# Tokenizer prologue: swapped spread mask built in place on the Pool engine, weight scaling moved to ScalarE, and start-up waits regrouped

A Trainium2 kernel in raw Bass, reviewed for correctness before it was run.

## The reference

~~~python
import numpy as np
import jax
import jax.numpy as jnp
def _softmax(x, axis=-1):
    return jax.nn.softmax(x, axis=axis)
def _gelu(x):
    return jax.nn.gelu(x, approximate=True)
def _silu(x):
    return jax.nn.silu(x)
def _sigmoid(x):
    return jax.nn.sigmoid(x)
def _layernorm(x, axis=-1, eps=1e-05):
    m = jnp.mean(x, axis=axis, keepdims=True)
    v = jnp.var(x, axis=axis, keepdims=True)
    return (x - m) / jnp.sqrt(v + eps)
def _scatter_add(tgt, idx, src, axis=0):
    return tgt.at[idx].add(src)
def _segment_sum(src, seg, n):
    return jax.ops.segment_sum(src, seg, n)
kernel_name = 'mk_vit_tower_d1_tok_img256_r4_248e32'
def setup_inputs(seed: int=0):
    np.random.seed(seed)
    _w = jnp.asarray
    def _rec_inputs():
        import jax
        import jax.numpy as jnp
        _rk = jax.random.key(seed)
        x = -0.000125008 + 0.999885 * jax.random.normal(jax.random.fold_in(_rk, 1), (32, 64, 64, 64), jnp.float32)
        return x
    x = _rec_inputs()
    def _L0_tok_setup():
        import jax, jax.numpy as jnp
        import numpy as np
        B, C, H, W = (32, 64, 64, 64)
        STRIDE, HEADS = (4, 8)
        def _ln(x, w, b):
            mu = x.mean(-1, keepdims=True)
            var = ((x - mu) ** 2).mean(-1, keepdims=True)
            return (x - mu) * jax.lax.rsqrt(var + 1e-05) * w + b
        key = jax.random.key(seed)
        ks = jax.random.split(key, 4)
        return {'features': jax.random.normal(ks[0], (B, C, H, W), dtype=jnp.float32), 'ln_q_w': jnp.ones((C,), jnp.float32), 'ln_q_b': jnp.zeros((C,), jnp.float32), 'Wq': jax.random.normal(ks[1], (C, C), dtype=jnp.float32) * 0.02, 'ln_kv_w': jnp.ones((C,), jnp.float32), 'ln_kv_b': jnp.zeros((C,), jnp.float32), 'Wkv': jax.random.normal(ks[2], (2 * C, C), dtype=jnp.float32) * 0.02, 'proj_w': jax.random.normal(ks[3], (C, C), dtype=jnp.float32) * 0.02, 'proj_b': jnp.zeros((C,), jnp.float32), 'conv_stride': STRIDE, 'num_heads': HEADS}
    _L0_tok_all = _L0_tok_setup()
    _L0_tok_in = {k: v for k, v in _L0_tok_all.items() if k in ('ln_q_w', 'ln_q_b', 'Wq', 'ln_kv_w', 'ln_kv_b', 'Wkv', 'proj_w', 'proj_b')}
    del _L0_tok_all
    def _L0_attn_setup():
        import jax, jax.numpy as jnp
        import numpy as np
        from jax import lax
        def _scan_combine(c1, c2):
            a1, b1 = c1
            a2, b2 = c2
            return (a1 * a2, a2 * b1 + b2)
        key = jax.random.key(seed)
        ks = jax.random.split(key, 6)
        B, L, Cin, N, Cout = (4, 1024, 64, 128, 64)
        s = 0.02
        return {'x': jax.random.normal(ks[0], (B, L, Cin), dtype=jnp.float32), 'Wx': jax.random.normal(ks[1], (Cin, N), dtype=jnp.float32) * s, 'bx': jnp.zeros((N,), dtype=jnp.float32), 'Wbc': jax.random.normal(ks[2], (Cin, 2 * N), dtype=jnp.float32) * s, 'bbc': jnp.zeros((2 * N,), dtype=jnp.float32), 'Wd': jax.random.normal(ks[3], (Cin, N), dtype=jnp.float32) * s, 'bd': jnp.zeros((N,), dtype=jnp.float32), 'Wy': jax.random.normal(ks[4], (N, Cout), dtype=jnp.float32) * s, 'by': jnp.zeros((Cout,), dtype=jnp.float32)}
    _L0_attn_all = _L0_attn_setup()
    _L0_attn_in = {k: v for k, v in _L0_attn_all.items() if k in ('Wx', 'bx', 'Wbc', 'bbc', 'Wd', 'bd', 'Wy', 'by')}
    del _L0_attn_all
    def _L0_ffn_setup():
        import jax, jax.numpy as jnp
        import numpy as np
        INPUT_WIDTH = 64
        DEPTH = 7
        OUTPUT_WIDTH = 64
        N_NODES = 2 ** (DEPTH + 1) - 1
        key = jax.random.key(seed)
        k_x, k_w1, k_w2 = jax.random.split(key, 3)
        init1 = 1.0 / np.sqrt(INPUT_WIDTH)
        x = jax.random.normal(k_x, (2, 256, INPUT_WIDTH), dtype=jnp.float32)
        w1s = jax.random.uniform(k_w1, (N_NODES, INPUT_WIDTH), jnp.float32, -init1, init1)
        b1s = jnp.zeros((N_NODES,), jnp.float32)
        w2s = jax.random.uniform(k_w2, (N_NODES, INPUT_WIDTH, OUTPUT_WIDTH), jnp.float32, -init1, init1)
        b2s = jnp.zeros((N_NODES, OUTPUT_WIDTH), jnp.float32)
        return {'x': x, 'w1s': w1s, 'b1s': b1s, 'w2s': w2s, 'b2s': b2s}
    _L0_ffn_all = _L0_ffn_setup()
    _L0_ffn_in = {k: v for k, v in _L0_ffn_all.items() if k in ('w1s', 'b1s', 'w2s', 'b2s')}
    del _L0_ffn_all
    return {'x': x, 'L0_tok_ln_q_w': _L0_tok_in['ln_q_w'], 'L0_tok_ln_q_b': _L0_tok_in['ln_q_b'], 'L0_tok_Wq': _L0_tok_in['Wq'], 'L0_tok_ln_kv_w': _L0_tok_in['ln_kv_w'], 'L0_tok_ln_kv_b': _L0_tok_in['ln_kv_b'], 'L0_tok_Wkv': _L0_tok_in['Wkv'], 'L0_tok_proj_w': _L0_tok_in['proj_w'], 'L0_tok_proj_b': _L0_tok_in['proj_b'], 'L0_attn_Wx': _L0_attn_in['Wx'], 'L0_attn_bx': _L0_attn_in['bx'], 'L0_attn_Wbc': _L0_attn_in['Wbc'], 'L0_attn_bbc': _L0_attn_in['bbc'], 'L0_attn_Wd': _L0_attn_in['Wd'], 'L0_attn_bd': _L0_attn_in['bd'], 'L0_attn_Wy': _L0_attn_in['Wy'], 'L0_attn_by': _L0_attn_in['by'], 'L0_ffn_w1s': _L0_ffn_in['w1s'], 'L0_ffn_b1s': _L0_ffn_in['b1s'], 'L0_ffn_w2s': _L0_ffn_in['w2s'], 'L0_ffn_b2s': _L0_ffn_in['b2s']}
def reference(x, L0_tok_ln_q_w, L0_tok_ln_q_b, L0_tok_Wq, L0_tok_ln_kv_w, L0_tok_ln_kv_b, L0_tok_Wkv, L0_tok_proj_w, L0_tok_proj_b, L0_attn_Wx, L0_attn_bx, L0_attn_Wbc, L0_attn_bbc, L0_attn_Wd, L0_attn_bd, L0_attn_Wy, L0_attn_by, L0_ffn_w1s, L0_ffn_b1s, L0_ffn_w2s, L0_ffn_b2s):
    import jax
    import jax.numpy as jnp
    def _L0_tok_ref(features, ln_q_w, ln_q_b, Wq, ln_kv_w, ln_kv_b, Wkv, proj_w, proj_b, conv_stride, num_heads):
        import jax, jax.numpy as jnp
        import numpy as np
        B, C, H, W = (32, 64, 64, 64)
        STRIDE, HEADS = (4, 8)
        def _ln(x, w, b):
            mu = x.mean(-1, keepdims=True)
            var = ((x - mu) ** 2).mean(-1, keepdims=True)
            return (x - mu) * jax.lax.rsqrt(var + 1e-05) * w + b
        s = conv_stride
        b, c, hh, ww = features.shape
        h, w = (hh // s, ww // s)
        hw, n, d = (h * w, s * s, c // num_heads)
        scale = c ** (-0.5)
        x = features.reshape(b, c, h, s, w, s)
        reduce_feats = x.mean((3, 5)).reshape(b, c, hw).transpose(0, 2, 1)
        unf = x.transpose(0, 1, 2, 4, 3, 5).reshape(b, c, hw, n).transpose(0, 2, 3, 1)
        q = _ln(reduce_feats, ln_q_w, ln_q_b) @ Wq.T
        q = q.reshape(b, hw, num_heads, d).transpose(0, 2, 1, 3)
        kv = _ln(unf, ln_kv_w, ln_kv_b) @ Wkv.T
        kv = kv.reshape(b, hw, n, 2, num_heads, d).transpose(3, 0, 4, 1, 2, 5)
        k, v = (kv[0], kv[1])
        attn = jax.nn.softmax(jnp.einsum('bhpd,bhpnd->bhpn', q * scale, k), axis=-1)
        aggre = jnp.einsum('bhpn,bhpnd->bhpd', attn, v)
        aggre = aggre.transpose(0, 2, 1, 3).reshape(b, hw, c)
        return reduce_feats + aggre @ proj_w.T + proj_b
    def _L0_attn_ref(x, Wx, bx, Wbc, bbc, Wd, bd, Wy, by):
        import jax, jax.numpy as jnp
        import numpy as np
        from jax import lax
        def _scan_combine(c1, c2):
            a1, b1 = c1
            a2, b2 = c2
            return (a1 * a2, a2 * b1 + b2)
        x_proj = x @ Wx + bx
        BC = x @ Wbc + bbc
        delta = x @ Wd + bd
        Bm, C = jnp.split(BC, 2, axis=-1)
        A_bar = jnp.exp(-jax.nn.softplus(delta))
        B_bar = (1.0 - A_bar) * Bm
        u = B_bar * x_proj
        _, h = lax.associative_scan(_scan_combine, (A_bar, u), axis=1)
        y = C * h
        return y @ Wy + by
    def _L0_ffn_ref(x, w1s, b1s, w2s, b2s):
        import jax, jax.numpy as jnp
        import numpy as np
        INPUT_WIDTH = 64
        DEPTH = 7
        OUTPUT_WIDTH = 64
        N_NODES = 2 ** (DEPTH + 1) - 1
        B, S, D = x.shape
        flat_x = x.reshape(B * S, D)
        T = flat_x.shape[0]
        current = jnp.zeros((T,), dtype=jnp.int32)
        all_nodes = []
        all_logits = []
        for _ in range(DEPTH + 1):
            all_nodes.append(current)
            score = jnp.einsum('td,td->t', flat_x, w1s[current]) + b1s[current]
            all_logits.append(score)
            choice = ((jnp.sign(score) + 1.0) / 2.0).astype(jnp.int32)
            current = current * 2 + choice + 1
        logits = jnp.stack(all_logits, axis=1)
        path_weights = jax.nn.gelu(jnp.abs(logits), approximate=False)
        out = jnp.zeros((T, OUTPUT_WIDTH), dtype=x.dtype)
        for i in range(DEPTH + 1):
            nodes_i = all_nodes[i]
            t_i = jnp.einsum('td,tdo->to', flat_x, w2s[nodes_i]) + b2s[nodes_i]
            out = out + t_i * path_weights[:, i][:, None]
        return out.reshape(B, S, OUTPUT_WIDTH)
    h = _L0_tok_ref(x, L0_tok_ln_q_w, L0_tok_ln_q_b, L0_tok_Wq, L0_tok_ln_kv_w, L0_tok_ln_kv_b, L0_tok_Wkv, L0_tok_proj_w, L0_tok_proj_b, 4, 8)
    h = h + _L0_attn_ref(_layernorm(h, axis=-1), L0_attn_Wx, L0_attn_bx, L0_attn_Wbc, L0_attn_bbc, L0_attn_Wd, L0_attn_bd, L0_attn_Wy, L0_attn_by)
    h = h + _L0_ffn_ref(_layernorm(h, axis=-1), L0_ffn_w1s, L0_ffn_b1s, L0_ffn_w2s, L0_ffn_b2s)
    return h
_drawn_inputs = setup_inputs
def setup_inputs(seed=0):
    import zlib
    import numpy as np
    out = dict(_drawn_inputs(seed))
    spreads = {'L0_tok_ln_q_w': (1.0, 0.6),
     'L0_tok_ln_q_b': (0.0, 2.0),
     'L0_tok_ln_kv_w': (1.0, 0.2),
     'L0_tok_ln_kv_b': (0.0, 0.1),
     'L0_tok_proj_b': (0.0, 0.1),
     'L0_attn_bx': (0.0, 0.1),
     'L0_attn_bbc': (0.0, 0.1),
     'L0_attn_bd': (0.0, 0.8),
     'L0_attn_by': (0.0, 0.1),
     'L0_ffn_b1s': (0.0, 0.1),
     'L0_ffn_b2s': (0.0, 0.1)}
    factors = {'L0_attn_Wd': 3.392, 'L0_tok_Wq': 2.701}
    for name, (base, spread) in spreads.items():
        noise = np.random.default_rng([zlib.crc32(name.encode()), seed]).standard_normal(out[name].shape)
        drawn = base * np.exp(spread * noise) if base else spread * noise
        out[name] = jnp.asarray(drawn.astype(out[name].dtype))
    for name, factor in factors.items():
        out[name] = (out[name] * factor).astype(out[name].dtype)
    return out
~~~

## The kernel before

This version passed the check below.

Parts that the change does not touch are left out, as marked.

~~~python
import numpy as np
import concourse.bass as bass
from concourse import mybir
from contextlib import ExitStack
F32 = mybir.dt.float32
F32R = mybir.dt.float32r
ALU = mybir.AluOpType
ACT = mybir.ActivationFunctionType
AX = mybir.AxisListType
P = 128
B, C, HW = 32, 64, 64
S = 4
TH = HW // S
TOK = TH * TH
NP = S * S
HEADS = 8
HD = C // HEADS
PIX = HW * HW
TILES = B // 2
CH = 512
NCH = PIX // CH
ORDER = [0, 4, 2, 6, 1, 5, 3, 7]
EPS = 1e-5
NX = 3
N_ST = 128
DELTA_TOP = 80.0
BF16 = mybir.dt.bfloat16
def front(nc, ctx, banks, x):
    f = {}
    for slot, parts in ((1, (("w_p", (4, N_ST), F32), ("w_d", (2, N_ST), F32), ("w_y", (C,), F32), ("b_p", (5,), F32), ("top_d", (1,), F32), ("top", (1,), F32),
# ... lines 31 to 37 left out
        for name, shape, dt in parts:
            n = int(np.prod(shape))
            words = n // 2 if dt == BF16 else n
            v = x[:, slot, at:at + words]
# ... lines 42 to 49 left out
    f["proj"] = banks.enter_context(nc.psum_tensor("s_proj", [P, 2, CH], F32))
    for n in ("delta", "ln2"):
        f["bank_" + n] = banks.enter_context(nc.psum_tensor("s_" + n, [P, CH], F32))
    for n in ("zeroed loaded negated parts mask centred2 squared2 var2 ln2 rstd2 norm2 proj_bx proj_c proj_d "
              "below_top exp_delta softplus decayed one_minus gated driven scanned gated_y").split():
        f["is_" + n] = ctx.enter_context(nc.semaphore("r_" + n))
    return f
FRONT_LOADS, ZEROED = 16 * 12, 5
def half(b):
    return slice(C * b, C * b + C)
def tokenizer(nc, ctx, A, h1, avg, cen, x, f):
    def sb(name, shape, dt=F32):
        return ctx.enter_context(nc.sbuf_tensor(name, shape, dt))
    def bank(name):
        return ctx.enter_context(nc.psum_tensor(name, [P, CH], F32))
    def sem(name):
        return ctx.enter_context(nc.semaphore(name))
    x_v = A["x"].rearrange("(t b) c h w -> t (b c) (h w)", b=2)
    x_sq = sb("x_sq", [P, NCH, CH])
    v_sb = sb("v_sb", [P, 2, NCH, CH])
    qk = sb("qk", [P, NCH, CH])
    va = sb("va", [P, NCH, CH])
    half_px = sb("half_px", [P, TH, 2, HW])
    quarter_px = sb("quarter_px", [P, TH, HW])
# ... lines 74 to 84 left out
    rs2 = sb("rs2", [P, 2 * TOK])
    rq = sb("rq", [P, TOK])
    qs = sb("qs", [P, TOK])
    w_ld = sb("w_ld", [P, 4, P])
    w_sc = sb("w_sc", [P, 3, P])
    w_kv = sb("w_kv", [P, 2, P])
    w_out = sb("w_out", [P, P])
    gq = sb("gq", [P, P])
    vec = sb("vec", [P, 8])
    avg_px = sb("avg_px", [P, P])
    sel = sb("sel", [P, 2, 32])
    msel = sb("msel", [P, 2, 32])
    e_f = va[:, 0:2, :].rearrange("p a (b m) -> p (a b) m", m=P)
    e_sw = sb("e_sw", [P, NCH, P])
    eps = sb("eps", [P, 1])
    b_k = [f["proj"][:, i, :] for i in range(2)]
    b_v = [f["bank_delta"], f["bank_ln2"]]
    b_a = ctx.enter_context(nc.psum_tensor("b_a", [P, 2, CH], F32))
    b_s, b_x = bank("b_s"), bank("b_x")
    x_in = [sem(f"x_in{i}") for i in range(NX)]
    names = (
        "px_halved px_quartered pooled pooled_squared pooled_biased q_moments q_mean_sq q_var q_ln q_rstd q_product "
        "q_scaled q_ready squared moments square_sums kv_mean_sq kv_var kv_clamped kv_ln kv_rstd kv_product v_copied "
        "qk_ready scores scores_scaled scores_max scores_shifted exps exp_sum exp_recip exps_scaled weights "
        "a_spread va_ready halved quartered paired folded attn_out h1_ready")
    done = {n: sem(n) for n in names.split()}
    LOADS, CENTRED, MASKS, FOLDED, SWAPPED = 16 * 6, 8, 31, 7, 9
    zeroed, loaded, masks, scaled, prod, folded, x_top, top_pooled = (sem(n) for n in
        ("w_zeroed", "w_loaded", "w_masks", "w_scaled", "w_prod", "w_folded", "x_top", "top_pooled"))
    TOP = PIX // 2
    block = ctx.enter_context(nc.Block(no_gpsimd_drain=True))
    @block.sync
    def _(sp):
        for b in range(2):
            sp.dma_start(vec[C * b:C * b + C, 0:5], A["tok_vectors"]).then_inc(loaded, 16)
        sp.wait_ge(zeroed, 3)
        for b in range(2):
            s = slice(C * b, C * b + C)
            o = slice(C * (1 - b), C * (1 - b) + C)
            w = A["tok_weights"].rearrange("c (k d) -> c k d", k=4)
            sp.dma_start(w_ld[s, :, s], w).then_inc(loaded, 16)
            sp.dma_start(w_out[o, s], w[:, 3, :]).then_inc(loaded, 16)
        sp.wait_ge(x_in[0], 16)
        for t in range(1, NX):
            sp.dma_start(x[:, t, :], x_v[t, :, :]).then_inc(x_in[t], 16)
    @block.gpsimd
    def _(pool):
        g = nc.gpsimd
        n = [0]
        def step(ins):
            ins.then_inc(masks, 1)
            n[0] += 1
            pool.wait_ge(masks, n[0])
        def band(view, fill_outside, lo_base, lo_pat, lo_mul, hi_base, hi_pat, hi_mul):
            step(g.affine_select(out=view, in_=view, compare_op=ALU.is_ge, fill=fill_outside, base=lo_base,
                                 pattern=lo_pat, channel_multiplier=lo_mul))
# ... lines 141 to 143 left out
        for m in range(2):
            v = avg[:, C * m:C * m + C]
            band(v, 0.0, -C * m, [[0, C]], 1, C * m + C - 1, [[0, C]], -1)
        step(g.memset(cen[:, :], 0.0))
        step(g.affine_select(out=cen[:, :], in_=cen[:, :], compare_op=ALU.not_equal, fill=1.0, base=0,
                             pattern=[[-1, P]], channel_multiplier=1))
        step(g.tensor_tensor(cen[:, :], cen[:, :], avg[:, :], ALU.subtract))
        step(g.memset(sel[:, :, :], 0.0))
        for e in range(2):
            v = sel[:, e, 16 * e:16 * e + 16]
            step(g.memset(v, 1.0))
            band(v, 0.0, 0, [[-HD, 16]], 1, HD - 1, [[HD, 16]], -1)
        step(g.memset(msel[:, :, :], 0.0))
        for e in range(2):
            for b in range(2):
                v = msel[:, e, 16 * e + 8 * b:16 * e + 8 * b + 8]
                step(g.memset(v, 1.0 / C))
                band(v, 0.0, -C * b, [[0, 8]], 1, C * b + C - 1, [[0, 8]], -1)
        step(g.memset(e_f[:, :, :], 1.0))
        band(e_f[:, :, :], 0.0, 0, [[16 * HD, NCH], [1, P]], -HD, HD - 1, [[-16 * HD, NCH], [-1, P]], HD)
    @block.vector
    def _(v):
        nc.vector.memset(w_ld[:, :, :], 0.0).then_inc(zeroed, 1)
        nc.vector.memset(w_out[:, :], 0.0).then_inc(zeroed, 1)
        nc.vector.memset(eps[:, :], EPS).then_inc(zeroed, 1)
        def pool_half(h):
            nc.vector.tensor_reduce(rs2[:, 128 * h:128 * h + 128].rearrange("p (h w) -> p h w", w=TH),
                                    x[:, 0, TOP * h:TOP * h + TOP].rearrange("p (h s w u) -> p h w s u", s=S, w=TH, u=S),
                                    AX.XY, ALU.add).then_inc(done["pooled"] if h else top_pooled, 1)
        v.wait_ge(loaded, LOADS)
        v.wait_ge(masks, CENTRED)
        for i, w in ((0, 0), (1, 2), (2, 2)):
            nc.vector.tensor_scalar(w_sc[:, i, :], w_ld[:, i, :], vec[:, w:w + 1], None, ALU.mult).then_inc(scaled, 1)
        nc.vector.tensor_scalar(avg_px[:, :], avg[:, :], 1.0 / NP, None, ALU.mult).then_inc(folded, 1)
        v.wait_ge(x_top, 16)
        pool_half(0)
        v.wait_ge(prod, 1)
        for i in range(2):
            nc.vector.tensor_copy(w_kv[:, i, :], b_k[0][:, P * (i + 1):P * (i + 2)]).then_inc(folded, 1)
        nc.vector.tensor_scalar(gq[:, :], b_k[0][:, 0:P], C ** -0.5 / NP, None, ALU.mult).then_inc(folded, 1)
        nc.vector.tensor_scalar(vec[:, 5:6], b_k[1][:, 0:1], C ** -0.5, None, ALU.mult).then_inc(folded, 1)
        nc.vector.tensor_copy(vec[:, 6:7], b_k[1][:, 1:2]).then_inc(folded, 1)
        v.wait_ge(x_in[0], 16)
        v.wait_ge(top_pooled, 1)
        pool_half(1)
        v.wait_ge(prod, 2)
        nc.vector.tensor_tensor(vec[:, 7:8], b_v[0][:, 0:1], vec[:, 4:5], ALU.add).then_inc(folded, 1)
        v.wait_ge(masks, MASKS)
        for b in range(2):
            s, o = slice(C * b, C * b + C), slice(C * (1 - b), C * (1 - b) + C)
            nc.vector.tensor_copy(e_sw[:, :, s], e_f[:, :, o]).then_inc(folded, 1)
    @block.tensor
    def _(pe):
        pe.wait_ge(scaled, 3)
        pe.wait_ge(masks, CENTRED)
        for i in range(3):
            nc.tensor.matmul(b_k[0][:, P * i:P * (i + 1)], cen[:, :], w_sc[:, i, :], start=True, stop=True)
        nc.tensor.matmul(b_k[1][:, 0:1], w_ld[:, 0, :], vec[:, 1:2], start=True, stop=True)
        nc.tensor.matmul(b_k[1][:, 1:2], w_ld[:, 2, :], vec[:, 3:4], start=True, stop=True).then_inc(prod, 1)
        pe.wait_ge(folded, 6)
        nc.tensor.matmul(b_v[0][:, 0:1], w_ld[:, 3, :], vec[:, 6:7], start=True, stop=True).then_inc(prod, 1)
    def live(t):
        return 0 <= t < TILES
    def px(t, j, s=slice(0, P)):
        return x[s, t % NX, CH * j:CH * j + CH]
    LO, HI = slice(0, C), slice(C, P)
    def slot_free(eng, tile):
        eng.wait_ge(done["kv_product"], NCH * (tile + 1))
        eng.wait_ge(done["moments"], tile + 1)
        eng.wait_ge(done["squared"], 4 * (tile + 1))
        eng.wait_ge(done["px_halved"], 2 * tile)
    b_p2, b_d, b_l2 = f["proj"], f["bank_delta"], f["bank_ln2"]
    two = lambda a: a.rearrange("p (b t) -> p b t", b=2)
    @block.sync
    def _(sp):
        for t in range(NX, TILES):
            sp.wait_ge(done["kv_product"], NCH * (t - NX + 1))
            sp.wait_ge(done["moments"], t - NX + 1)
            sp.wait_ge(done["squared"], 4 * (t - NX + 1))
            sp.wait_ge(done["pooled"], t - NX + 1)
            sp.dma_start(x[:, t % NX, :], x_v[t, :, :]).then_inc(x_in[t % NX], 16)
        loaded = f["is_loaded"]
        slot_free(sp, TILES - 3)
        w = A["scan_weights"].rearrange("c (k n) -> c k n", k=4)
        for b in range(2):
            sp.dma_start(f["w_p"][half(b), :, :], w).then_inc(loaded, 16)
        sp.dma_start(f["b_p"][:, 0:4], A["scan_biases"]).then_inc(loaded, 16)
        for b in range(2):
            sp.dma_start(f["b_p"][half(b), 4:5], A["L0_attn_by"].rearrange("(c o) -> c o", o=1)).then_inc(loaded, 16)
        sp.dma_start(f["w_y"][:, :], A["L0_attn_Wy"]).then_inc(loaded, 16)
        sp.wait_ge(f["is_zeroed"], ZEROED)
        slot_free(sp, TILES - 2)
        for b in range(2):
            sp.dma_start(f["w_d"][half(b), b, :], w[:, 3, :]).then_inc(loaded, 16)
        for b in range(2):
            sp.dma_start(f["b1"][C * b:C * b + 3, 0:NODES], A["b1r"].broadcast_to([3, NODES])).then_inc(loaded, 16)
            sp.dma_start(f["w1"][half(b), 0:NODES], A["w1T"]).then_inc(loaded, 16)
    @block.scalar
    def _(act):
        a = nc.scalar
        def square(t, part):
            if not live(t):
                return
            if part == 0:
                act.wait_ge(x_in[t % NX], 16 * (t // NX + 1))
                if t > 0:
                    act.wait_ge(done["square_sums"], t)
            a.activation(x_sq[:, 2 * part:2 * part + 2, :], x[:, t % NX, 1024 * part:1024 * part + 1024].rearrange("p (j n) -> p j n", n=CH),
                         ACT.Square).then_inc(done["squared"], 1)
        def pool_square(t):
# ... lines 254 to 256 left out
            if t > 0:
                act.wait_ge(done["q_moments"], t)
            a.activation(rs2[:, TOK:2 * TOK], rs2[:, 0:TOK], ACT.Square, scale=NP ** -0.5).then_inc(done["pooled_squared"], 1)
        def pool_bias(t):
            if not live(t):
                return
            act.wait_ge(done["pooled"], t + 1)
            a.activation(h1[:, TOK * t:TOK * t + TOK], rs2[:, 0:TOK], ACT.Identity, scale=1.0 / NP, bias=vec[:, 7:8]).then_inc(done["pooled_biased"], 1)
        def q_mean(t):
            if not live(t):
# ... lines 267 to 273 left out
                return
            act.wait_ge(done["q_var"], t + 1)
            a.activation(rq[:, :], rq[:, :], ACT.Ln, bias=eps[:, :]).then_inc(done["q_ln"], 1)
        def q_rstd(t):
            if not live(t):
                return
            act.wait_ge(done["q_ln"], t + 1)
            a.activation(rq[:, :], rq[:, :], ACT.Exp, scale=-0.5).then_inc(done["q_rstd"], 1)
        def q_final(t):
            if not live(t):
                return
            act.wait_ge(done["q_scaled"], t + 1)
            if t > 1:
                act.wait_ge(done["qk_ready"], NCH * (t - 1))
            a.activation(q4[:, t % 2, :, :].rearrange("p h (w s) -> p (h w) s", s=S),
                         qs[:, :].rearrange("p (n s) -> p n s", s=1).broadcast_to([P, TOK, S]),
                         ACT.Identity, bias=vec[:, 5:6]).then_inc(done["q_ready"], 1)
        def kv_mean(t):
            if not live(t):
                return
            act.wait_ge(done["moments"], t + 1)
            if t > 0:
                act.wait_ge(done["kv_var"], t)
            a.activation(msq[:, :], b_x[:, :], ACT.Square).then_inc(done["kv_mean_sq"], 1)
        def kv_clamp(t):
# ... lines 299 to 307 left out
        def kv_rstd(t):
            if not live(t):
                return
            act.wait_ge(done["kv_ln"], t + 1)
            a.activation(rkv[:, :], rkv[:, :], ACT.Exp, scale=-0.5).then_inc(done["kv_rstd"], 1)
        def copy_v(t, n):
            if not live(t):
                return
            act.wait_ge(done["kv_product"], NCH * t + n + 1)
            if t > 1:
                act.wait_ge(done["va_ready"], 4 * (t - 2) + n // 2 + 1)
            a.activation(v_sb[:, t % 2, n, :], b_v[n % 2][:, :], ACT.Copy).then_inc(done["v_copied"], 1)
        def softmax_exp(t):
            if not live(t):
                return
            act.wait_ge(done["scores_shifted"], 2 * t + 2)
            a.activation(b_s[:, :], b_s[:, :], ACT.Exp).then_inc(done["exps"], 1)
        act.dma_start(x[:, 0, 0:TOP], x_v[0, :, 0:TOP]).then_inc(x_top, 16)
        act.dma_start(x[:, 0, TOP:PIX], x_v[0, :, TOP:PIX]).then_inc(x_in[0], 16)
        act.preload_act_table_set("natural_log_exp_and_others")
        act.wait_ge(x_top, 16)
        act.wait_ge(zeroed, 3)
        act.wait_ge(folded, FOLDED)
        for t in range(TILES + 2):
            kv_ln(t - 2)
            q_ln(t - 1)
            kv_rstd(t - 2)
            copy_v(t - 2, 7)
            q_rstd(t - 1)
            copy_v(t - 1, 0)
            q_final(t - 1)
            square(t - 1, 2)
            softmax_exp(t - 2)
            copy_v(t - 1, 1)
            kv_mean(t - 1)
# ... lines 343 to 360 left out
        act.wait_ge(f["is_ln2"], 1)
        a.activation(r2[:, :], r2[:, :], ACT.Exp, scale=-0.5).then_inc(f["is_rstd2"], 1)
        act.wait_ge(f["is_negated"], 1)
        act.wait_ge(f["is_proj_d"], 1)
        a.activation(mag[:, :], b_d[:, :], ACT.Relu, scale=-1.0, bias=f["top_d"][:, :]).then_inc(f["is_below_top"], 1)
        act.wait_ge(f["is_below_top"], 1)
        a.activation(mag[:, :], mag[:, :], ACT.Exp, scale=-1.0, bias=f["top"][:, :]).then_inc(f["is_exp_delta"], 1)
        act.wait_ge(f["is_exp_delta"], 1)
        a.activation(mag[:, :], mag[:, :], ACT.Ln, bias=1.0).then_inc(f["is_softplus"], 1)
        act.wait_ge(f["is_softplus"], 1)
        a.activation(f["decay"][:, 0, :], mag[:, :], ACT.Exp, scale=-1.0).then_inc(f["is_decayed"], 1)
        act.wait_ge(f["is_centred2"], 2)
        a.activation(sq2[:, :], b_l2[:, 0:TOK], ACT.Square).then_inc(f["is_squared2"], 1)
        act.wait_ge(f["is_decayed"], 1)
        a.activation(f["om"][:, 0, :], f["decay"][:, 0, :], ACT.Identity, scale=-1.0, bias=1.0).then_inc(f["is_one_minus"], 1)
        act.wait_ge(f["is_var2"], 2)
        act.wait_ge(f["is_norm2"], 1)
        a.activation(r2[:, :], b_l2[:, TOK:2 * TOK], ACT.Ln, bias=eps2[:, :]).then_inc(f["is_ln2"], 1)
        act.wait_ge(f["is_ln2"], 2)
        a.activation(r2[:, :], r2[:, :], ACT.Exp, scale=-0.5).then_inc(f["is_rstd2"], 1)
        act.wait_ge(f["is_centred2"], 3)
        a.activation(sq2[:, :], b_l2[:, 0:TOK], ACT.Square).then_inc(f["is_squared2"], 1)
    @block.gpsimd
    def _(pool):
        g = nc.gpsimd
        H2 = TH // 2
        def halve(t, h):
            if not 0 < t < TILES:
                return
            pool.wait_ge(x_in[t % NX], 16 * (t // NX + 1))
            v = x[:, t % NX, :].rearrange("p (h s w) -> p h s w", s=S, w=HW)
            s = slice(H2 * h, H2 * h + H2)
            if t > 1:
                pool.wait_ge(done["px_quartered"], 2 * (t - 2) + h + 1)
            g.tensor_tensor(half_px[:, s, :, :], v[:, s, 0:2, :], v[:, s, 2:4, :], ALU.add).then_inc(done["px_halved"], 1)
        def quarter(t, h):
            if not 0 < t < TILES:
                return
            s = slice(H2 * h, H2 * h + H2)
            pool.wait_ge(done["px_halved"], 2 * t + h - 1)
            if t > 1:
                pool.wait_ge(done["pooled"], t)
            g.tensor_tensor(quarter_px[:, s, :], half_px[:, s, 0, :], half_px[:, s, 1, :], ALU.add).then_inc(done["px_quartered"], 1)
        def fold_rows(t, e):
            if not live(t):
                return
            pool.wait_ge(done["va_ready"], 4 * t + 2 * e + 2)
            v = va[:, 4 * e:4 * e + 4, :].rearrange("p j (h s w) -> p (j h) s w", s=S, w=HW)
            p1 = pre1[:, :].rearrange("p (g s w) -> p g s w", s=2, w=HW)
            if t > 0 or e > 0:
# ... lines 411 to 421 left out
        def fold_pairs(t):
# ... lines 423 to 425 left out
            if t > 0:
                pool.wait_ge(done["folded"], t)
            p2 = pre2[:, :, :].rearrange("p h (w u) -> p (h w) u", u=S)
            g.tensor_tensor(pre3[:, :, :], p2[:, :, 0:2], p2[:, :, 2:4], ALU.add).then_inc(done["paired"], 1)
        def fold_last(t):
# ... lines 431 to 433 left out
            if t > 0:
                pool.wait_ge(done["attn_out"], t)
            g.tensor_tensor(pre4[:, :], pre3[:, :, 0], pre3[:, :, 1], ALU.add).then_inc(done["folded"], 1)
        def part_masks():
            part_on, mask = f["part_on"], f["is_mask"]
# ... lines 439 to 443 left out
        for t in range(TILES + 4):
# ... lines 445 to 455 left out
            fold_rows(t - 3, 0)
    @block.vector
    def _(v):
        d = nc.vector
        def slot(n):
            return 4 * (n // 4) + ORDER[n] // 2
# ... lines 462 to 469 left out
        def qk_mul(t, n):
# ... lines 471 to 473 left out
            if n == 0:
                v.wait_ge(done["q_ready"], t + 1)
            v.wait_ge(done["kv_product"], NCH * t + n + 1)
            if n % 4 == 0 and t > 0:
                v.wait_ge(done["scores"], 2 * (t - 1) + n // 4 + 1)
            d.tensor_tensor(qk[:, slot(n), :].rearrange("p (h s w) -> p h s w", s=S, w=HW),
                            b_k[n % 2][:, :].rearrange("p (h s w) -> p h s w", s=S, w=HW),
                            q4[:, t % 2, 2 * j:2 * j + 2, :].rearrange("p h (o w) -> p h o w", o=1).broadcast_to([P, 2, S, HW]),
                            ALU.mult).then_inc(done["qk_ready"], 1)
        def va_mul(t, i):
            if not live(t):
                return
            n = 2 * i
            v.wait_ge(done["a_spread"], 4 * t + i + 1)
            if t == 0 and n == 0:
                v.wait_ge(folded, SWAPPED)
            if n == 0:
                v.wait_ge(done["v_copied"], NCH * (t + 1))
            if n % 4 == 0 and t > 0:
                v.wait_ge(done["halved"], 2 * (t - 1) + n // 4 + 1)
            at = slot(n)
            d.tensor_tensor(va[:, at:at + 3:2, :], b_a[:, :, :], v_sb[:, t % 2, n:n + 2, :], ALU.mult).then_inc(done["va_ready"], 1)
        def kv_var(t):
            if not live(t):
                return
            v.wait_ge(done["kv_mean_sq"], t + 1)
            v.wait_ge(done["square_sums"], t + 1)
            if t > 0:
# ... lines 502 to 579 left out
        def bias_parts(first):
# ... lines 581 to 594 left out
            for i in range(3):
                d.tensor_scalar(sel[:, i, :], part[:, i, :], f["part_on"][:, i:i + 1], None, ALU.mult).then_inc(parts, 1)
            v.wait_ge(parts, 8)
            d.tensor_tensor(total[:, :], sel[:, 0, :], sel[:, 1, :], ALU.add).then_inc(parts, 1)
# ... lines 599 to 603 left out
        def scan_first():
# ... lines 605 to 612 left out
            for b in range(2):
                s = slice(TOK * b, TOK * b + TOK)
                d.tensor_tensor_scan(states[:, s], decay[:, 0, s], drive[:, s], 0.0, ALU.mult, ALU.add).then_inc(f["is_scanned"], 1)
            v.wait_ge(f["is_scanned"], 2)
            v.wait_ge(f["is_proj_c"], 1)
            d.scalar_tensor_tensor(two(y[:, :]), b_p2[:, :, 0:TOK], b_p[:, 2:3], two(states[:, :]), ALU.add, ALU.mult).then_inc(f["is_gated_y"], 1)
        for t in range(TILES + 4):
# ... lines 620 to 653 left out
            if first:
                normalise_first(1)
                scan_first()
    @block.tensor
    def _(pe):
        mm = nc.tensor.matmul
        def kv(t, n):
            if not live(t):
                return
            j, i = ORDER[n], n % 2
            if n == 0:
                pe.wait_ge(x_in[t % NX], 16 * (t // NX + 1))
                if t == 0:
                    pe.wait_ge(x_top, 16)
            m = NCH * t + n
            if m > 1:
                pe.wait_ge(done["qk_ready"], m - 1)
                pe.wait_ge(done["v_copied"], m - 1)
            mm(b_k[i][LO, :], w_kv[LO, 0, LO], px(t, j, LO), start=True, stop=True)
            mm(b_v[i][HI, :], w_kv[LO, 1, LO], px(t, j, LO), start=True, stop=True)
            mm(b_v[i][LO, :], w_kv[HI, 1, HI], px(t, j, HI), start=True, stop=True)
            mm(b_k[i][HI, :], w_kv[HI, 0, HI], px(t, j, HI), start=True, stop=True).then_inc(done["kv_product"], 1)
        def spread(t, i):
            if not live(t):
                return
            if i == 0:
                pe.wait_ge(done["weights"], 2 * t + 2)
            m = 4 * t + i
            if m == 0:
                pe.wait_ge(folded, SWAPPED)
            if m > 0:
                pe.wait_ge(done["va_ready"], m)
            lo, hi = ORDER[2 * i], ORDER[2 * i + 1]
            mm(b_a[LO, 0, :], e_sw[LO, lo, LO], a_sb[LO, :], start=True, stop=True)
            mm(b_a[HI, 0, :], e_sw[LO, lo, HI], a_sb[LO, :], start=True, stop=True)
            mm(b_a[LO, 1, :], e_sw[HI, hi, LO], a_sb[HI, :], start=True, stop=True)
            mm(b_a[HI, 1, :], e_sw[HI, hi, HI], a_sb[HI, :], start=True, stop=True).then_inc(done["a_spread"], 1)
        def scores(t, e):
            if not live(t):
                return
            pe.wait_ge(done["qk_ready"], NCH * t + 4 * e + 4)
            if e == 0 and t > 0:
                pe.wait_ge(done["weights"], 2 * t)
            for c in range(4):
                i = mm(b_s[32 * c:32 * c + 32, :], sel[:, e, :], qk[:, 4 * e + c, :], start=e == 0, stop=e == 1)
            i.then_inc(done["scores"], 1)
        def mean(t):
            if not live(t):
                return
            pe.wait_ge(done["q_scaled"], t + 1)
            if t == 0:
                pe.wait_ge(masks, MASKS)
            for e in range(2):
                for c in range(4):
                    i = mm(b_x[32 * c:32 * c + 32, :], msel[:, e, :], px(t, 2 * c + e), start=e == 0, stop=e == 1)
            i.then_inc(done["moments"], 1)
        def square_sum(t):
            if not live(t):
                return
            pe.wait_ge(done["squared"], 4 * t + 4)
            pe.wait_ge(done["kv_mean_sq"], t + 1)
            if t > 2:
                pe.wait_ge(done["h1_ready"], t - 2)
            for e in range(2):
                for c in range(4):
                    i = mm(b_x[32 * c:32 * c + 32, :], msel[:, e, :], x_sq[:, 2 * c + e, :], start=e == 0, stop=e == 1)
            i.then_inc(done["square_sums"], 1)
        def q_moments(t):
            if not live(t):
                return
            pe.wait_ge(done["pooled_squared"], t + 1)
            if t == 0:
                pe.wait_ge(folded, FOLDED)
            if t > 0:
                pe.wait_ge(done["kv_var"], t)
            mm(b_x[LO, :], avg_px[LO, LO], rs2[LO, :], start=True, stop=True)
            mm(b_x[HI, :], avg_px[HI, HI], rs2[HI, :], start=True, stop=True).then_inc(done["q_moments"], 1)
        def q_mm(t):
            if not live(t):
                return
            pe.wait_ge(done["q_var"], t + 1)
            mm(b_x[LO, 0:TOK], gq[LO, LO], rs2[LO, 0:TOK], start=True, stop=True)
            mm(b_x[HI, 0:TOK], gq[HI, HI], rs2[HI, 0:TOK], start=True, stop=True).then_inc(done["q_product"], 1)
        def out_mm(t):
            if not live(t):
                return
            pe.wait_ge(done["folded"], t + 1)
            if t + 3 < TILES:
                pe.wait_ge(done["kv_mean_sq"], t + 4)
# ... lines 743 to 747 left out
        def centre_first(i):
            if i > 0:
                pe.wait_ge(f["is_norm2"], i)
            else:
                pe.wait_ge(done["v_copied"], NCH * TILES)
                pe.wait_ge(done["h1_ready"], 3)
            mm(b_l2[:, 0:TOK], cen[:, :], h1[:, TOK * i:TOK * i + TOK], start=True, stop=True).then_inc(f["is_centred2"], 1)
# ... lines 755 to 766 left out
        def inputs_first():
            pe.wait_ge(done["qk_ready"], NCH * TILES)
            pe.wait_ge(f["is_norm2"], 1)
            for at, kind in ((0, 1), (TOK, 0)):
# ... lines 771 to 778 left out
        for t in range(TILES + 4):
# ... lines 780 to 793 left out
                centre_first(2)
                delta_first(1)
                outputs_first()
            kv(t - 1, 4)
            square_sum(t - 1)
            scores(t - 1, 0)
            kv(t - 1, 5)
            spread(t - 2, 0)
            if t == TILES + 1:
                variance_first(0)
            kv(t - 1, 6)
            q_moments(t)
            kv(t - 1, 7)
            spread(t - 2, 1)
            kv(t, 0)
            scores(t - 1, 1)
            q_mm(t)
            spread(t - 2, 2)
I32 = mybir.dt.int32
U32 = mybir.dt.uint32
NODES = 255
LEVELS = 8
NT = TILES * 4
ROW = 144
UNITS = 12
GRP = 32
BLK = 128
TOKENS = B * TOK
NBLK = (TOKENS + GRP * (BLK - 1)) // BLK
NBLK += -NBLK % 8
X0, P0, H0, ID0 = 0, 64, 76, 140
KT = 7
REG = TOKENS // BLK + 1
SPARE = GRP * REG
CHN, QC = TILES // 2, 8
def scan_and_route(nc, ctx, banks, A, h1, avg, cen, f, wt, gid, row0, ident, rows_d):
    def sb(name, shape, dt=F32):
        return ctx.enter_context(nc.sbuf_tensor("r_" + name, shape, dt))
    def sem(name):
        return ctx.enter_context(nc.semaphore("r_" + name))
# ... lines 834 to 853 left out
    def bank(name, n=1):
        return banks.enter_context(nc.psum_tensor("s_" + name, [P, n, CH], F32))
# ... lines 856 to 869 left out
    CONST_LN, CONST_ROUTE, CONST_ALL = 2, 11, 15
# ... lines 871 to 916 left out
    def _(pool):
# ... lines 918 to 967 left out
        def scatter(c, k):
# ... lines 969 to 974 left out
            if c < CHN - 2:
# ... lines 976 to 985 left out
                if k == 7 and live(c + 3):
                    pool.wait_ge(softplus, 2 * (c + 3) + 2)
            g.indirect_dma_start(rows_d, bass.IndirectOffsetOnAxis(ap=slot_i[:, c % 2, k:k + 1], axis=0), pay[:, c % 2, k, :], None).then_inc(scattered[c % 2], 16)
        BEFORE = QC - 2
        for c in range(CHN + 1):
# ... lines 991 to 997 left out
    def _(act):
# ... lines 999 to 1015 left out
        def recip_std2(c, k):
            if not live(c):
                return
            act.wait_ge(ln2, 2 * c + k + 1)
            a.activation(r2[:, :], r2[:, :], ACT.Exp, scale=-0.5).then_inc(rstd2, 1)
        def delta_kept(c, k):
            if not live(c):
# ... lines 1023 to 1025 left out
            if i > 0:
                act.wait_ge(decayed, i)
            a.activation(mag[:, :], b_d[:, :], ACT.Relu, scale=-1.0, bias=top_d[:, :]).then_inc(below_top, 1)
        def delta_exp(c, k):
            if not live(c):
                return
            act.wait_ge(below_top, 2 * c + k + 1)
            a.activation(mag[:, :], mag[:, :], ACT.Exp, scale=-1.0, bias=top[:, :]).then_inc(exp_delta, 1)
        def soft_plus(c, k):
            if not live(c):
# ... lines 1036 to 1038 left out
        def decay_exp(c, k):
# ... lines 1040 to 1043 left out
            if i > 1:
                act.wait_ge(scanned, 2 * (i - 1))
            a.activation(decay[:, i % 2, :], mag[:, :], ACT.Exp, scale=-1.0).then_inc(decayed, 1)
        def complement(c, k):
            if not live(c):
# ... lines 1049 to 1051 left out
            if i > 1:
                act.wait_ge(driven, i - 1)
            a.activation(om[:, i % 2, :], decay[:, i % 2, :], ACT.Identity, scale=-1.0, bias=1.0).then_inc(one_minus, 1)
        def residual(c, k):
            if not live(c):
# ... lines 1057 to 1059 left out
            if i > 1:
                act.wait_ge(h_rows, i - 1)
                act.wait_ge(centred3, i - 1)
            a.activation(h2[:, i % 2, :], b_p2[:, 0, TOK:2 * TOK], ACT.Identity, bias=b_p[:, 4:5]).then_inc(h2_ready, 1)
        def square3(c, k):
            if not live(c):
# ... lines 1066 to 1079 left out
        def recip_std3(c, k):
            if not live(c):
                return
            act.wait_ge(ln3, 2 * c + k + 1)
            a.activation(r3[:, :], r3[:, :], ACT.Exp, scale=-0.5).then_inc(rstd3, 1)
        def turned_rows(c, k, at):
            return pay[:, c % 2, 4 * k:4 * k + 4, at:at + C].rearrange("p (b f) c -> p f b c", b=2)
# ... lines 1087 to 1153 left out
    def _(v):
# ... lines 1155 to 1205 left out
        def level(c, l):
# ... lines 1207 to 1209 left out
            else:
                d.tensor_scalar(bits[:, q, l, :], lg[:, q, :, l], 0.0, None, ALU.is_gt).then_inc(chosen, 1)
            v.wait_ge(chosen, 14 * c + 2 * l + 1)
            d.copy_predicated(lg[:, q, :, l + 1:l + 1 + s], bits[:, q, l, :].rearrange("p (n o) -> p n o", o=1).broadcast_to([P, QC, s]).bitcast(U32),
# ... lines 1214 to 1455 left out
def mix_blocks(nc, ctx, block, routed, wt, gid, row0, ident, rows_d, out_d):
    def sb(name, shape, dt=F32):
        return ctx.enter_context(nc.sbuf_tensor(name, shape, dt))
    def sem(name):
        return ctx.enter_context(nc.semaphore(name))
    ROWS, RING = 16, 4
    PAIRS, TURN = NBLK // 2, ROWS // 2
    TURNS, PEELED = NBLK // ROWS, 2
# ... lines 1464 to 1469 left out
    turned = [[ctx.enter_context(nc.psum_tensor(f"turned{i}{n}", [P, 512], F32)) for n in "ab"] for i in range(2)]
    ob = [ctx.enter_context(nc.psum_tensor(f"mixed_bank{i}", [P, 512], F32)) for i in range(2)]
    rb = [ctx.enter_context(nc.psum_tensor(f"back_bank{i}", [P, 512], F32)) for i in range(2)]
# ... lines 1473 to 1490 left out
    def _(sp):
        def load(k, i):
            b = ROWS * k + i
            if due(b - ROWS + 1):
                sp.wait_ge(scaled, b - ROWS + 1)
                sp.wait_ge(turned_b, b - ROWS + 1)
                sp.wait_ge(written[i], 16 * k)
# ... lines 1498 to 1508 left out
    def _(v):
        d = nc.vector
        def step(k, j):
            m = TURN * k + j
            for h in range(2):
                if there(m):
# ... lines 1515 to 1519 left out
                    d.tensor_tensor(xs[:, i % RING, :, :], rows[:, i, X0:X0 + C].rearrange("p (o c) -> p o c", o=1).broadcast_to([P, UNITS, C]),
                                    rows[:, i, P0:P0 + UNITS].rearrange("p (u o) -> p u o", o=1).broadcast_to([P, UNITS, C]), ALU.mult).then_inc(scaled, 1)
                if there(m - 1):
                    b, i = 2 * m - 2 + h, (2 * j - 2 + h) % ROWS
# ... lines 1524 to 1566 left out
    def _(pe):
        mm = nc.tensor.matmul
        def step(k, j):
            m = TURN * k + j
            for h in range(2):
                if there(m):
                    b, i = 2 * m + h, 2 * j + h
                    pe.wait_ge(scaled, b + 1)
                    if due(b - 1):
                        pe.wait_ge(kept_a, b - 1)
# ... lines 1577 to 1583 left out
                    pe.wait_ge(weighed, m + 1)
                    nc.tensor.transpose(turned[h][1][:, 2 * P:3 * P], rows[:, i, 16:ROW], ident[:, :]).then_inc(turned_b, 1)
            if there(m - 1):
                i = (2 * j - 2) % RING
# ... lines 1588 to 1596 left out
            if there(m - 2):
                pe.wait_ge(mixed_kept, m - 1)
                if due(m - 3):
                    pe.wait_ge(back_kept, m - 3)
                nc.tensor.transpose(rb[j % 2][:, 0:P], oT[:, j % 2, :], ident[:, :]).then_inc(back, 1)
        pe.wait_ge(tables_ready, 2)
        pe.wait_ge(logits_kept, 4 * CHN)
# ... lines 1604 to 1614 left out
def program(nc, A, out):
    rows_d = nc.dram_tensor("rows_by_group", ((SPARE + 1) * BLK, ROW), F32, kind="Internal").ap()
    with ExitStack() as top:
        h1, avg, cen = (top.enter_context(nc.sbuf_tensor(n, [P, w], F32)) for n, w in (("h1", TILES * TOK), ("avg", P), ("cen", P)))
        x = top.enter_context(nc.sbuf_tensor("x_px", [P, NX, PIX], F32))
# ... lines 1620 to 1623 left out
        wt = top.enter_context(nc.sbuf_tensor("wt", [P, GRP, KT, C], F32))
        gid, row0 = (top.enter_context(nc.sbuf_tensor(n, [1, P], I32)) for n in ("gid", "row0"))
        ident = top.enter_context(nc.sbuf_tensor("ident", [P, P], F32))
# ... lines 1627 to 1634 left out
_INS = ["x", "L0_attn_Wy", "L0_attn_by", "L0_ffn_b2s"]
def kernel(**inputs):
# ... lines 1637 to 1648 left out
    A = {n: nc.dram_tensor("in_" + n, a.shape, mybir.dt.from_np(a.dtype), kind="ExternalInput").ap() for n, a in arrays.items()}
    out = nc.dram_tensor("out", (TOKENS, C), F32, kind="ExternalOutput").ap()
# ... lines 1651 to 1654 left out
~~~

## The change

The change shortens the path from the first input load to the first query statistics. GpSimd builds the half-swapped spread mask directly in `e_sw` instead of staging `e_f` inside `va` and having VectorE swap its halves. ScalarE scales the three weight blocks while VectorE pools the first tile, and the output-bias matmul moves behind the first `q_moments`. Each consumer then waits only for the mask and folding steps it needs, through `SELECTED`, `MASKS`, `folded >= 1` and `FOLDED`.

~~~diff
--- before.py
+++ after.py
@@ -93,9 +93,8 @@
     vec = sb("vec", [P, 8])
     avg_px = sb("avg_px", [P, P])
     sel = sb("sel", [P, 2, 32])
     msel = sb("msel", [P, 2, 32])
-    e_f = va[:, 0:2, :].rearrange("p a (b m) -> p (a b) m", m=P)
     e_sw = sb("e_sw", [P, NCH, P])
     eps = sb("eps", [P, 1])
     b_k = [f["proj"][:, i, :] for i in range(2)]
     b_v = [f["bank_delta"], f["bank_ln2"]]
@@ -107,9 +106,9 @@
         "q_scaled q_ready squared moments square_sums kv_mean_sq kv_var kv_clamped kv_ln kv_rstd kv_product v_copied "
         "qk_ready scores scores_scaled scores_max scores_shifted exps exp_sum exp_recip exps_scaled weights "
         "a_spread va_ready halved quartered paired folded attn_out h1_ready")
     done = {n: sem(n) for n in names.split()}
-    LOADS, CENTRED, MASKS, FOLDED, SWAPPED = 16 * 6, 8, 31, 7, 9
+    LOADS, CENTRED, SELECTED, MASKS, FOLDED = 16 * 6, 8, 28, 34, 7
     zeroed, loaded, masks, scaled, prod, folded, x_top, top_pooled = (sem(n) for n in
         ("w_zeroed", "w_loaded", "w_masks", "w_scaled", "w_prod", "w_folded", "x_top", "top_pooled"))
     TOP = PIX // 2
     block = ctx.enter_context(nc.Block(no_gpsimd_drain=True))
@@ -158,10 +157,11 @@
             for b in range(2):
                 v = msel[:, e, 16 * e + 8 * b:16 * e + 8 * b + 8]
                 step(g.memset(v, 1.0 / C))
                 band(v, 0.0, -C * b, [[0, 8]], 1, C * b + C - 1, [[0, 8]], -1)
-        step(g.memset(e_f[:, :, :], 1.0))
-        band(e_f[:, :, :], 0.0, 0, [[16 * HD, NCH], [1, P]], -HD, HD - 1, [[-16 * HD, NCH], [-1, P]], HD)
+        step(g.memset(e_sw[:, :, :], 1.0))
+        for b in range(2):
+            band(e_sw[:, :, C * b:C * b + C], 0.0, C * (1 - b), [[16 * HD, NCH], [1, C]], -HD, HD - 1 - C * (1 - b), [[-16 * HD, NCH], [-1, C]], HD)
     @block.vector
     def _(v):
         nc.vector.memset(w_ld[:, :, :], 0.0).then_inc(zeroed, 1)
         nc.vector.memset(w_out[:, :], 0.0).then_inc(zeroed, 1)
@@ -169,40 +169,32 @@
         def pool_half(h):
             nc.vector.tensor_reduce(rs2[:, 128 * h:128 * h + 128].rearrange("p (h w) -> p h w", w=TH),
                                     x[:, 0, TOP * h:TOP * h + TOP].rearrange("p (h s w u) -> p h w s u", s=S, w=TH, u=S),
                                     AX.XY, ALU.add).then_inc(done["pooled"] if h else top_pooled, 1)
-        v.wait_ge(loaded, LOADS)
         v.wait_ge(masks, CENTRED)
-        for i, w in ((0, 0), (1, 2), (2, 2)):
-            nc.vector.tensor_scalar(w_sc[:, i, :], w_ld[:, i, :], vec[:, w:w + 1], None, ALU.mult).then_inc(scaled, 1)
         nc.vector.tensor_scalar(avg_px[:, :], avg[:, :], 1.0 / NP, None, ALU.mult).then_inc(folded, 1)
         v.wait_ge(x_top, 16)
         pool_half(0)
+        v.wait_ge(x_in[0], 16)
+        v.wait_ge(top_pooled, 1)
+        pool_half(1)
+        v.wait_ge(loaded, LOADS)
         v.wait_ge(prod, 1)
         for i in range(2):
             nc.vector.tensor_copy(w_kv[:, i, :], b_k[0][:, P * (i + 1):P * (i + 2)]).then_inc(folded, 1)
         nc.vector.tensor_scalar(gq[:, :], b_k[0][:, 0:P], C ** -0.5 / NP, None, ALU.mult).then_inc(folded, 1)
         nc.vector.tensor_scalar(vec[:, 5:6], b_k[1][:, 0:1], C ** -0.5, None, ALU.mult).then_inc(folded, 1)
         nc.vector.tensor_copy(vec[:, 6:7], b_k[1][:, 1:2]).then_inc(folded, 1)
-        v.wait_ge(x_in[0], 16)
-        v.wait_ge(top_pooled, 1)
-        pool_half(1)
         v.wait_ge(prod, 2)
         nc.vector.tensor_tensor(vec[:, 7:8], b_v[0][:, 0:1], vec[:, 4:5], ALU.add).then_inc(folded, 1)
-        v.wait_ge(masks, MASKS)
-        for b in range(2):
-            s, o = slice(C * b, C * b + C), slice(C * (1 - b), C * (1 - b) + C)
-            nc.vector.tensor_copy(e_sw[:, :, s], e_f[:, :, o]).then_inc(folded, 1)
     @block.tensor
     def _(pe):
         pe.wait_ge(scaled, 3)
         pe.wait_ge(masks, CENTRED)
         for i in range(3):
             nc.tensor.matmul(b_k[0][:, P * i:P * (i + 1)], cen[:, :], w_sc[:, i, :], start=True, stop=True)
         nc.tensor.matmul(b_k[1][:, 0:1], w_ld[:, 0, :], vec[:, 1:2], start=True, stop=True)
         nc.tensor.matmul(b_k[1][:, 1:2], w_ld[:, 2, :], vec[:, 3:4], start=True, stop=True).then_inc(prod, 1)
-        pe.wait_ge(folded, 6)
-        nc.tensor.matmul(b_v[0][:, 0:1], w_ld[:, 3, :], vec[:, 6:7], start=True, stop=True).then_inc(prod, 1)
     def live(t):
         return 0 <= t < TILES
     def px(t, j, s=slice(0, P)):
         return x[s, t % NX, CH * j:CH * j + CH]
@@ -282,8 +274,10 @@
         def q_final(t):
             if not live(t):
                 return
             act.wait_ge(done["q_scaled"], t + 1)
+            if t == 0:
+                act.wait_ge(folded, FOLDED)
             if t > 1:
                 act.wait_ge(done["qk_ready"], NCH * (t - 1))
             a.activation(q4[:, t % 2, :, :].rearrange("p h (w s) -> p (h w) s", s=S),
                          qs[:, :].rearrange("p (n s) -> p n s", s=1).broadcast_to([P, TOK, S]),
@@ -324,11 +318,13 @@
             a.activation(b_s[:, :], b_s[:, :], ACT.Exp).then_inc(done["exps"], 1)
         act.dma_start(x[:, 0, 0:TOP], x_v[0, :, 0:TOP]).then_inc(x_top, 16)
         act.dma_start(x[:, 0, TOP:PIX], x_v[0, :, TOP:PIX]).then_inc(x_in[0], 16)
         act.preload_act_table_set("natural_log_exp_and_others")
+        act.wait_ge(loaded, LOADS)
+        for i, w in ((0, 0), (1, 2), (2, 2)):
+            a.activation(w_sc[:, i, :], w_ld[:, i, :], ACT.Identity, scale=vec[:, w:w + 1]).then_inc(scaled, 1)
         act.wait_ge(x_top, 16)
         act.wait_ge(zeroed, 3)
-        act.wait_ge(folded, FOLDED)
         for t in range(TILES + 2):
             kv_ln(t - 2)
             q_ln(t - 1)
             kv_rstd(t - 2)
@@ -484,10 +480,8 @@
             if not live(t):
                 return
             n = 2 * i
             v.wait_ge(done["a_spread"], 4 * t + i + 1)
-            if t == 0 and n == 0:
-                v.wait_ge(folded, SWAPPED)
             if n == 0:
                 v.wait_ge(done["v_copied"], NCH * (t + 1))
             if n % 4 == 0 and t > 0:
                 v.wait_ge(done["halved"], 2 * (t - 1) + n // 4 + 1)
@@ -664,8 +658,9 @@
             if n == 0:
                 pe.wait_ge(x_in[t % NX], 16 * (t // NX + 1))
                 if t == 0:
                     pe.wait_ge(x_top, 16)
+                    pe.wait_ge(folded, FOLDED)
             m = NCH * t + n
             if m > 1:
                 pe.wait_ge(done["qk_ready"], m - 1)
                 pe.wait_ge(done["v_copied"], m - 1)
@@ -679,9 +674,9 @@
             if i == 0:
                 pe.wait_ge(done["weights"], 2 * t + 2)
             m = 4 * t + i
             if m == 0:
-                pe.wait_ge(folded, SWAPPED)
+                pe.wait_ge(masks, MASKS)
             if m > 0:
                 pe.wait_ge(done["va_ready"], m)
             lo, hi = ORDER[2 * i], ORDER[2 * i + 1]
             mm(b_a[LO, 0, :], e_sw[LO, lo, LO], a_sb[LO, :], start=True, stop=True)
@@ -701,9 +696,9 @@
             if not live(t):
                 return
             pe.wait_ge(done["q_scaled"], t + 1)
             if t == 0:
-                pe.wait_ge(masks, MASKS)
+                pe.wait_ge(masks, SELECTED)
             for e in range(2):
                 for c in range(4):
                     i = mm(b_x[32 * c:32 * c + 32, :], msel[:, e, :], px(t, 2 * c + e), start=e == 0, stop=e == 1)
             i.then_inc(done["moments"], 1)
@@ -722,9 +717,9 @@
             if not live(t):
                 return
             pe.wait_ge(done["pooled_squared"], t + 1)
             if t == 0:
-                pe.wait_ge(folded, FOLDED)
+                pe.wait_ge(folded, 1)
             if t > 0:
                 pe.wait_ge(done["kv_var"], t)
             mm(b_x[LO, :], avg_px[LO, LO], rs2[LO, :], start=True, stop=True)
             mm(b_x[HI, :], avg_px[HI, HI], rs2[HI, :], start=True, stop=True).then_inc(done["q_moments"], 1)
@@ -802,8 +797,11 @@
             if t == TILES + 1:
                 variance_first(0)
             kv(t - 1, 6)
             q_moments(t)
+            if t == 0:
+                pe.wait_ge(folded, 6)
+                mm(b_v[0][:, 0:1], w_ld[:, 3, :], vec[:, 6:7], start=True, stop=True).then_inc(prod, 1)
             kv(t - 1, 7)
             spread(t - 2, 1)
             kv(t, 0)
             scores(t - 1, 1)
~~~

## The check

The check is the build for the chip, then a run in the instruction-level simulator with its race detector on. The run must end, and the outputs must be finite and agree with the reference within bounds. The ways it can end:

A. it passes
B. a data race: two accesses to the same memory (SBUF, PSUM or DRAM) that nothing orders, a PSUM bank conflict among them
C. a semaphore race: a wait that different increments can meet, or an increment or clear that is not ordered with a wait and can change what the wait sees
D. deadlock or hang: instructions wait on each other for ever, whether the build finds the cycle, the simulator stops, or the run times out
E. NaN or inf turns up in an output or on the way
F. wrong values: finite, but they differ from the reference by more than the check allows
G. a read of memory that was never written or still holds another tile's data, or an access out of bounds
H. the build refuses the kernel: no space, an operand or instruction that the hardware rules do not allow, or a check of the builder such as low-precision accumulation
I. the chip stops the program with an error

## The review, before the run

The changed thresholds need counting first.

**`masks`.** Every `step` adds one.
- `CENTRED = 8`: the avg memset (1), two `band` calls, then memset, select and subtract on `cen` (3). With one memset in the omitted lines, `band` is two steps.
- `sel`: 1 + 2·(1 + 2) = 7, reaching 15.
- `msel`: 1 + 4·(1 + 2) = 13, reaching 28. `SELECTED = 28` is right.
- The old `e_f` part was 1 + 2, reaching 31. This equals the old `MASKS` and confirms two steps per `band`.
- The new part is one `step(g.memset(e_sw[:, :, :], 1.0))` outside the loop, then two `band` calls: 1 + 2·2 = 5. The final value is 33.

The constant now reads `MASKS` = 34. That would fit a memset inside the loop, 28 + 2·3, but there is only one memset. No other instruction shown increments `masks`; `part_masks` uses `f["is_mask"]`.

`spread(0, 0)` executes `pe.wait_ge(masks, MASKS)`, so TensorE waits for 34 on a semaphore that stops at 33. This happens in PE loop trip t = 2. `a_spread` is never incremented, `va_mul(0, 0)` on VectorE blocks, and the folding and output chain follows. Nothing can release it.

**Mask contents.** Column m' of half b must equal old column C·(1−b)+m'. The bases `C * (1 - b)` and `HD - 1 - C * (1 - b)` give exactly that. Dropping the `va` alias removes the old WAR hazard, so dropping `SWAPPED` from `va_mul` is safe.

**`folded`.** VectorE increments it in order: `avg_px` 1, `w_kv` 2 and 3, `gq` 4, `vec[5]` 5, `vec[6]` 6, `vec[7]` 7. `q_moments(0)` needs only `avg_px`, so 1 suffices. The moved matmul needs `vec[6]`, so 6 suffices. `kv(0, 0)` waits for 7, which protects `w_kv` and also VectorE's reads of `b_k` and `b_v[0]` before those banks are overwritten. `q_mm(0)` comes after that wait.

**Start-up cycle check.** VectorE pools both halves before `prod`. ScalarE squares, `q_moments(0)` runs, TensorE waits `folded >= 6`, and VectorE reaches 6 from `prod` = 1. `prod` = 2 then yields `folded` = 7. There is no cycle here.

**Weights.** ScalarE waits `loaded >= LOADS` (96, six DMAs). The `w_ld` and `w_out` DMAs were issued after `zeroed >= 3`, so the memsets are ordered transitively. TensorE sees `w_sc`, `w_ld` and `vec` through `scaled >= 3`. Identity with a `[P, 1]` scale computes the same product as the old `tensor_scalar`.

**`sel` and `msel`.** `mean(0)` waits 28, which covers both, and the scores come after it as before.

**PSUM.** The moved matmul uses `b_v[0]` after VectorE's reads of `b_k`, and `q_moments` uses `b_x`. These are different banks.

**Second doubt.** ScalarE lost its up-front `folded` wait. `q_final(0)` regained it, but `pool_bias` reads `vec[:, 7:8]` with only a `pooled` wait. Its call is in omitted lines. If tile 0 calls it in trip 0, before `q_final(0)`, it races with the write of `vec[7]`. If it follows `q_final(0)` in trip 1, it is covered. Waiting for 7 in `q_final`, where 5 would do, suggests the covered order.

The least trusted place is `MASKS = 34` against 33 increments.

Chances: A 3%, B 6%, C 1%, D 85%, E 1%, F 1%, G 2%, H 1%, I 0%.

Forecast: D

## The result

The version deadlocked.

~~~text
DeadlockException: Deadlock detected!
simulate(): machine quiescent with 23 timeline(s) still parked — deadlock:
  core 0 I-1198: parked on SemWait { wait: SyncWait { sync_type: semaphore, id: 160, ant_name: Some("va_ready"), wait_mode: sem_ge_imm, wait_value: Some(2), wait_reg: None }, receive_overhead_ns: 35 }
  core 0 I-1200: parked on DeviceAcquire { device: Engine { engine: Pool, component: WAIT_STAGE }, role: OTHER, parts: DeviceParts { mask: 65535, mode: 0 } }
  core 0 I-1718: parked on SemWait { wait: SyncWait { sync_type: semaphore, id: 159, ant_name: Some("a_spread"), wait_mode: sem_ge_imm, wait_value: Some(1), wait_reg: None }, receive_overhead_ns: 11 }
  core 0 I-171: parked on SemWait { wait: SyncWait { sync_type: semaphore, id: 147, ant_name: Some("kv_product"), wait_mode: sem_ge_imm, wait_value: Some(16), wait_reg: None }, receive_overhead_ns: 0 }
  core 0 I-2903: parked on DeviceAcquire { device: Engine { engine: PE, component: WAIT_STAGE }, role: OTHER, parts: DeviceParts { mask: 65535, mode: 0 } }
  core 0 I-2903: parked on SemWait { wait: SyncWait { sync_type: semaphore, id: 169, ant_name: Some("w_masks"), wait_mode: sem_ge_imm, wait_value: Some(34), wait_reg: None }, receive_overhead_ns: 29 }
  core 0 I-2904: parked on DeviceAcquire { device: Engine { engine: PE, component: WAIT_STAGE }, role: OTHER, parts: DeviceParts { mask: 65535, mode: 0 } }
  core 0 I-2905: parked on DeviceAcquire { device: Engine { engine: PE, component: WAIT_STAGE }, role: OTHER, parts: DeviceParts { mask: 65535, mode: 0 } }
  core 0 I-2906: parked on DeviceAcquire { device: Engine { engine: PE, component: WAIT_STAGE }, role: OTHER, parts: DeviceParts { mask: 65535, mode: 0 } }
  core 0 I-2908: parked on DeviceAcquire { device: Engine { engine: PE, component: WAIT_STAGE }, role: OTHER, parts: DeviceParts { mask: 65535, mode: 0 } }
  core 0 I-350: parked on SemWait { wait: SyncWait { sync_type: semaphore, id: 147, ant_name: Some("kv_product"), wait_mode: sem_ge_imm, wait_value: Some(15), wait_reg: None }, receive_overhead_ns: 8 }
  core 0 I-352: parked on DeviceAcquire { device: Engine { engine: Activation, component: WAIT_STAGE }, role: OTHER, parts: DeviceParts { mask: 65535, mode: 0 } }
  The program has branches, so an instruction said to be still to come may never run.
  Core 0: PE is stuck at I-2903 (Matmult, kernel.py:682): w_masks (Sem169) is 33 and must be >= 34. Everything found on this core that adds to it has run; PL I-130 (TensorScalarAffineSelect, kernel.py:140) is the last in program order.
[cut]
~~~

## The repair

A later version passed the same check. Against the failing version:

~~~diff
--- before.py
+++ after.py
@@ -101,19 +101,19 @@
     b_a = ctx.enter_context(nc.psum_tensor("b_a", [P, 2, CH], F32))
     b_s, b_x = bank("b_s"), bank("b_x")
     x_in = [sem(f"x_in{i}") for i in range(NX)]
     names = (
         "px_halved px_quartered pooled pooled_squared pooled_biased q_moments q_mean_sq q_var q_ln q_rstd q_product "
         "q_scaled q_ready squared moments square_sums kv_mean_sq kv_var kv_clamped kv_ln kv_rstd kv_product v_copied "
         "qk_ready scores scores_scaled scores_max scores_shifted exps exp_sum exp_recip exps_scaled weights "
         "a_spread va_ready halved quartered paired folded attn_out h1_ready")
     done = {n: sem(n) for n in names.split()}
-    LOADS, CENTRED, SELECTED, MASKS, FOLDED = 16 * 6, 8, 28, 34, 7
+    LOADS, CENTRED, SELECTED, MASKS, FOLDED = 16 * 6, 8, 28, 33, 7
     zeroed, loaded, masks, scaled, prod, folded, x_top, top_pooled = (sem(n) for n in
         ("w_zeroed", "w_loaded", "w_masks", "w_scaled", "w_prod", "w_folded", "x_top", "top_pooled"))
     TOP = PIX // 2
     block = ctx.enter_context(nc.Block(no_gpsimd_drain=True))
     @block.sync
     def _(sp):
         for b in range(2):
             sp.dma_start(vec[C * b:C * b + C, 0:5], A["tok_vectors"]).then_inc(loaded, 16)
         sp.wait_ge(zeroed, 3)
~~~

## Why

The fault is a constant in `LOADS, CENTRED, SELECTED, MASKS, FOLDED = 16 * 6, 8, 28, 34, 7`, which disagrees with the GpSimd code that increments `masks`.

Each `step` adds one to `masks`, and each `band` is two steps. By the end of `msel` the count is 28, which equals `SELECTED`. The new mask code then adds one for `step(g.memset(e_sw[:, :, :], 1.0))`, which stands outside `for b in range(2):`. The two `band` calls inside that loop add four. The total is 28 + 1 + 4 = 33. A value of 34 would need one more step, for example a memset repeated for each half.

The before version confirms the unit. There, one memset and one `band` raised the count from 28 to 31, its `MASKS`.

In code order, GpSimd runs all its mask steps in the first `@block.gpsimd` section, ahead of any `fold_rows`. After that, nothing adds to `masks`. TensorE reaches `pe.wait_ge(masks, MASKS)` in `spread(0, 0)`, called as `spread(t - 2, 0)` in trip t = 2 of its loop. There it waits for an increment that no engine has left to give. The tool says the same: "w_masks (Sem169) is 33 and must be >= 34. Everything found on this core that adds to it has run".

The other parked waits follow from this one:
- The wait for `a_spread` of 1 is the one in `va_mul(0, 0)`. Only `spread(0, 0)` can meet it, and `spread(0, 0)` is the stuck call.
- The wait for `va_ready` of 2 is the one in `fold_rows(0, 0)`, behind `va_mul`. GpSimd is therefore a waiter here; its mask work already lies behind it.
- `kv(1, 5)` stands just before `spread(0, 0)` in trip 2, so `kv_product` can have reached 8 + 6 = 14. `kv(1, 6)` and `kv(1, 7)` stand after it. The waits for 15 and 16 therefore cannot be met.

This is one unsatisfiable wait with dependants queued behind it. It is not a cycle of engines that each hold something the other needs.

The repair changes one token, 34 to 33, and the later version passed. It cures the fault. GpSimd serialises its steps with `pool.wait_ge(masks, n[0])`, so 33 is reached only when the last select on `e_sw` has completed. TensorE therefore still waits for the whole mask before reading it. Removed, or lowered to 32 or less, this wait would no longer by itself cover the last select. An earlier wait on TensorE, such as the one in `q_moments(1)`, which depends on GpSimd's later pooling work, may order it anyway; neither variant was run.

The rest of the change stands unaltered in the passing version: the scaling on ScalarE, the moved bias matmul, the `SELECTED` wait in `mean`, and the regrouped `folded` waits. None of these had to be touched to pass.

The tool output is cut, so not every parked instruction is visible, and most entries carry no source line. Matching `kv_product` 15 and 16 to particular lines of ScalarE, VectorE or the load loop is not settled. It does not affect the cause.

## On a chip

It would do harm on a chip: TensorE would wait for ever on a semaphore value that no instruction produces, and the run would end in a timeout. This rests on the code's counts and on the Trainium skill's page "Debugging Trainium Hangs", which names unsatisfiable semaphore waits as a cause of kernel hangs; no chip run is shown.

## The review in hindsight

The review was right and named the exact numbers. The deciding step was to re-add the increments instead of accepting the new constant: "The new part is one `step(g.memset(e_sw[:, :, :], 1.0))` outside the loop, then two `band` calls: 1 + 2·2 = 5. The final value is 33."

It calibrated that count against the old `MASKS` of 31. That fixed `band` at two steps although part of its body is left out. It also placed the wait in trip t = 2, and predicted that `va_mul(0, 0)` would block on `a_spread`, which matches the parked wait for 1.

Its second doubt was the order of `pool_bias` against the write of `vec[:, 7:8]`, and it gave that a small chance. The repaired version kept those lines and passed with the race detector on, so the doubt did not come true in that run. No real flaw shows.

## What to carry to other kernels

When a change adds, removes or regroups steps that increment a semaphore, recount every step up to each named threshold, with loop trips and helper calls multiplied out. Note which steps stand outside the loop. Use the old constants to calibrate how much each helper adds. A threshold one above the final count hangs every engine that depends on it, and the repair here was the exact total, so that this wait still covers the last write.
